# A change to a kernel

A Trainium2 kernel in raw Bass. Each change is traced through the code before it is run; then its result is given, and at the end why.

## The inputs

From the reference program:

~~~python
kernel_name = 'mk_decoder_preln_d1_seqx_r4_4040d3'
~~~

The reference program's inputs, by name, type and shape:

~~~text
x: float32 [16, 128, 256]
ctx_1024: float32 [16, 128, 256]
L0_attn_w_q: float32 [256, 256]
L0_attn_w_k: float32 [256, 256]
L0_attn_w_v: float32 [256, 256]
L0_xattn_Wq: float32 [8, 128, 256]
L0_xattn_bq: float32 [8, 128]
L0_xattn_Wk: float32 [8, 128, 256]
L0_xattn_bk: float32 [8, 128]
L0_xattn_Wv: float32 [8, 128, 256]
L0_xattn_bv: float32 [8, 128]
L0_xattn_Wc: float32 [256, 1024]
L0_xattn_bc: float32 [256]
L0_ffn_rw1: float32 [256, 256]
L0_ffn_rb1: float32 [256]
L0_ffn_rw2: float32 [256, 8]
L0_ffn_rb2: float32 [8]
L0_ffn_ew1: float32 [8, 256, 512]
L0_ffn_eb1: float32 [8, 512]
L0_ffn_ew2: float32 [8, 512, 256]
L0_ffn_eb2: float32 [8, 256]
~~~

## The kernel

This version passes the check below. Parts that the changes do not touch are left out, as marked.

~~~python
from contextlib import ExitStack
import numpy as np
import concourse.bass as bass
from concourse import mybir
F32 = mybir.dt.float32
F16 = mybir.dt.float16
BF16 = mybir.dt.bfloat16
U32 = mybir.dt.uint32
ALU = mybir.AluOpType
ACT = mybir.ActivationFunctionType
AX = mybir.AxisListType.X
P = 128
B, L, D = 16, 128, 256
GB = 4
G = B // GB
TOK = GB * L
KC = D // P
H, DH = 8, 128
# ... lines 19 to 23 left out
UP = 256.0
DOWN = 1.0 / (UP * UP)
MID = 16.0
MID_DOWN = 1.0 / (MID * UP)
ATTN_SCALE = DOWN * DOWN / float(D) ** 0.5
# ... lines 29 to 39 left out
def attention_phase(nc, shared, dram, debug_out=None):
# ... lines 41 to 44 left out
    ident, iota8 = cols["ident"], cols["iota8"]
    with ExitStack() as ctx:
# ... lines 47 to 52 left out
        room = Room(up_f[:].rearrange("p e n -> p (e n)").bitcast(F16))
        w2h, w2l = room.take(KC, 3072), room.take(KC, 3072)
        w1h, w1l = room.take(KC, 768), room.take(KC, 768)
        ch = room.take(GB, D)
        r1h, r1l = sb("r1h", [P, KC, D], F16), sb("r1l", [P, KC, D], F16)
        wch, wcl = sb("wch", [P, H, D], F16), sb("wcl", [P, H, D], F16)
# ... lines 59 to 61 left out
        bias = sb("bias", [P, 3 * H])
# ... lines 63 to 70 left out
        xg, cg = sb("xg", [P, GB, D]), room.take(GB, D)
# ... lines 72 to 74 left out
        xTh, xTl, cTh, cTl = (room.take(KC, TOK) for _ in range(4))
        nh, nl, cl = (room.take(GB, D) for _ in range(3))
# ... lines 77 to 81 left out
        kT, qT = sb("kT", [P, H, TOK]), sb("qT", [P, H, TOK])
        v2 = sb("v2", [P, GB, H * DH])
        p2, pn2, pT2 = (sb(n, [P, 2, 4, P]) for n in ("p2", "pn2", "pT2"))
        mx2, nm2, sum2, inv2 = (sb(n, [P, 2, 4]) for n in ("mx2", "nm2", "sum2", "inv2"))
        oTh, oTl = sb("oTh", [P, 2, H, P], F16), sb("oTl", [P, 2, H, P], F16)
        x1, x2 = sb("x1", [P, GB, D]), sb("x2", [P, GB, D])
        row = sb("row", [P, GB, ROW], F16)
        rTh, rTl = sb("rTh", [P, KC, TOK], F16), sb("rTl", [P, KC, TOK], F16)
# ... lines 90 to 96 left out
        wcf = qT[:, 4:8, :].rearrange("p a b -> p (a b)").rearrange("p (h d) -> p h d", h=H)
# ... lines 98 to 101 left out
        wqf = qT[:, 0:4, :].rearrange("p a b -> p (a b)").rearrange("p (c n) -> p c n", c=KC)
        tpA, tpB, pj0, pj1, sc0, sc1, ov, op = (
            bank(n) for n in ("tpA", "tpB", "pj0", "pj1", "sc0", "sc1", "ov", "op"))
        pj, sc = (pj0, pj1), (sc0, sc1)
        tpA_full, tpA_free = sem("tpA_full"), sem("tpA_free")
        tpB_full, tpB_free = sem("tpB_full"), sem("tpB_free")
        pj_full, pj_free = (sem("pj0_full"), sem("pj1_full")), (sem("pj0_free"), sem("pj1_free"))
        sc_full, sc_free = (sem("sc0_full"), sem("sc1_full")), (sem("sc0_free"), sem("sc1_free"))
        ov_full, ov_free = sem("ov_full"), sem("ov_free")
        op_full, op_free = sem("op_full"), sem("op_free")
        TPA, TPB, PJ, SC, OV, OP = 8, 7, 18, (8, 6), 2, 6
        PROJ = 14
        LAST = (SC[0] * G - 3, SC[1] * G - 2)
        const_in, w1_in, wk_in, wv_in, wq_in = (sem(n) for n in ("const_in", "w1_in", "wk_in", "wv_in", "wq_in"))
        wc_in, r_in, xg_in, cg_in, table_in, bc_in = (
            sem(n) for n in ("wc_in", "r_in", "xg_in", "cg_in", "table_in", "bc_in"))
        ready, nhalf_set = sem("ready"), sem("nhalf_set")
        w1_hi, w1_lo, w2_hi, w2_lo, r1_hi, r1_lo = (
            sem(n) for n in ("w1_hi", "w1_lo", "w2_hi", "w2_lo", "r1_hi", "r1_lo"))
        ln = {k: {s: sem(f"ln{k}_{s}") for s in ("stats", "aggr", "var", "pow", "rstd", "xn", "hi", "lo")}
              for k in (1, 2, 3)}
        c_hi, c_lo = sem("c_hi"), sem("c_lo")
# ... lines 124 to 126 left out
        max2, neg2, inv2_done, norm2, x2_done = (
            sem(n) for n in ("max2", "neg2", "inv2_done", "norm2", "x2_done"))
# ... lines 129 to 132 left out
        wc_hi, wc_lo, bv_full, bc_done, o_hi = (sem(n) for n in ("wc_hi", "wc_lo", "bv_full", "bc_done", "o_hi"))
# ... lines 134 to 139 left out
        def _(sp):
# ... lines 141 to 144 left out
            sp.dma_start(cg[:], c_t[0]).then_inc(cg_in, 16)
            sp.dma_start(wkf, w2a[:, :, 0:1024]).then_inc(wk_in, 16)
            sp.dma_start(cst[:], consts).then_inc(table_in, 16)
            sp.dma_start(bias[:], xbias).then_inc(table_in, 16)
# ... lines 149 to 152 left out
            sp.dma_start(r1f, rw1).then_inc(r_in, 16)
            sp.dma_start(rw2s[:], rw2).then_inc(r_in, 16)
            sp.dma_start(rb1s[:], rb1).then_inc(r_in, 16)
            sp.dma_start(rb2s[:], rb2.rearrange("(a n) -> a n", a=1).broadcast_to([P, E])).then_inc(r_in, 16)
            with sp.Fori(1, G) as g:
                sp.wait_ge(c_lo, g)
                sp.dma_start(cg[:], c_t[g]).then_inc(cg_in, 16)
# ... lines 160 to 164 left out
            sp.wait_ge(pj_full[0], PJ * (G - 1) + PROJ)
            sp.wait_ge(pj_full[1], PJ * (G - 1) + PROJ)
# ... lines 167 to 170 left out
            if debug_out is not None:
# ... lines 172 to 175 left out
        def _(pool):
# ... lines 177 to 181 left out
            def front(g, r=None):
                for i, dst in enumerate((qr, kr)):
                    pool.wait_ge(pj_free[0], PJ * g + i + 1)
                    pool.wait_ge(pj_free[1], PJ * g + i + 1)
                    if r is not None:
                        pool.wait_ge(max1, g)
                    pool.tensor_tensor(dst[:, 0, :], rope[:, 0, :], rope[:, 2, :], ALU.add)
                    pool.tensor_tensor(dst[:, 1, :], rope[:, 3, :], rope[:, 1, :], ALU.subtract)\
                        .then_inc(rope_add, 1)
                    if i == 0 and r is not None:
                        power(3, r)
                power(2, g)
                if r is None:
                    pool.wait_ge(bc_done, 1)
                pool.wait_ge(ln[2]["xn"], g + 1)
                pool.tensor_tensor(x1[:], x1[:], bcs[:].unsqueeze(1).to_broadcast([P, GB, D]), ALU.add)\
                    .then_inc(x1_bias, 1)
            def back(g, more):
                for n in range(8):
                    if n == 6 and more:
                        power(1, g + 1)
                    if n >= 2:
                        pool.wait_ge((tpA_full, tpB_full)[n % 2],
                                     (TPA * g + 4, TPB * g + 3)[n % 2] + (n - 2) // 2 + 1)
                    pool.wait_ge(inv2_done, 8 * g + n + 1)
                    pool.tensor_tensor(pn2[:, n % 2], p2[:, n % 2],
                                       inv2[:, n % 2, :].unsqueeze(2).to_broadcast([P, 4, P]), ALU.mult)\
                        .then_inc(norm2, 1)
            power(1, 0)
            pool.wait_ge(bc_in, 16)
            front(0)
            with pool.Fori(0, G - 1) as g:
                back(g, True)
                front(g + 1, g)
            back(G - 1, False)
            power(3, G - 1)
        @block.scalar
        def _(act):
            copy = lambda out, in_, scale=1.0: act.activation(out, in_, ACT.Copy, scale=scale)
# ... lines 221 to 231 stand in the diff
            def project(g, kind, js):
                for j in js:
                    s = j % 2
                    act.wait_ge(pj_full[s], PJ * g + 2 + 4 * kind + j // 2 + 1)
                    if kind == 1:
                        h0 = 512 * (j % 2)
                        copy(v2[:, j // 2, h0:h0 + 512], pj[s][:], DOWN).then_inc(pj_free[s], 1)
                    else:
                        out, b = ((kT, H + j), None, (qT, j))[kind]
                        act.activation(out[:, j, :], pj[s][:], ACT.Identity, bias=bias[:, b:b + 1],
                                       scale=DOWN).then_inc(pj_free[s], 1)
            def rows_high(r):
                act.wait_ge(row_out, 16 * r + 16)
                high(3, r, row[:, :, 0:D])
            def router(r, u0, u1):
                for m in range(KC):
                    act.wait_ge(sc_full[m], (u0, u1)[m] + 2)
                    act.activation(th[:, m, :], sc[m][:], ACT.Tanh, bias=rb1half[:, m:m + 1],
                                   scale=0.5 * DOWN).then_inc(r_tanh, 1)
# ... lines 251 to 253 left out
            def weights_high(i, q, src):
                act.wait_ge(q, 16)
                copy(w2h[:, :, 1024 * i:1024 * i + 1024], src, UP).then_inc(w2_hi, 1)
            def front(g, r=None):
                for i, (bank_, full, free, use) in enumerate(((ov, ov_full, ov_free, OV * g), (op, op_full, op_free, OP * g))):
                    act.wait_ge(full, use + 1)
                    copy(v1[:, 2 * i:2 * i + 2, :], bank_[:], DOWN).then_inc(free, 1)
                if r is None:
                    weights_high(1, wv_in, wvf)
                project(g, 0, range(2))
                if r is not None:
                    rows_high(r)
                project(g, 0, range(2, 4))
                if r is None:
                    weights_high(2, wq_in, wqf)
                act.wait_ge(neg1, g + 1)
                for b in range(GB):
                    last = act.activation(p1[:, b, :], sc0[:, b * P:(b + 1) * P], ACT.Exp,
                                          bias=nm1[:, b:b + 1], scale=ATTN_SCALE, accum_out=sum1[:, b:b + 1])
                last.then_inc(sc_free[0], 1)
                project(g, 0, range(4, 8))
                act.wait_ge(tpA_full, TPA * g + 3)
                copy(pT1[:], tpA[:]).then_inc(tpA_free, 1)
                if r is not None:
                    act.wait_ge(sc_full[0], SC[0] * r + 7)
                    copy(rTh[:], sc0[:].bitcast(F16)).then_inc(sc_free[0], 1)
                project(g, 1, range(4))
                if r is not None:
                    act.wait_ge(rope_add, 2 * g + 2)
                    router(r, SC[0] * r + 6, SC[1] * r + 4)
                else:
                    act.wait_ge(r_in, 64)
                    copy(r1h[:], r1f, UP).then_inc(r1_hi, 1)
                    copy(rb1half[:], rb1s[:], 0.5).then_inc(r1_hi, 1)
                    project(g, 1, range(4, 6))
                    act.wait_ge(wc_in, 16)
                    copy(wch[:], wcf, UP).then_inc(wc_hi, 1)
                high(2, g, nh[:])
                project(g, 1, range(4 if r is not None else 6, 8))
                act.wait_ge(tpA_full, TPA * g + 4)
                copy(xTh[:], tpA[:].bitcast(F16)).then_inc(tpA_free, 1)
                if r is not None:
                    gate_exp(r)
            def up_high(i):
                act.wait_ge(up_in[i], 16)
# ... lines 299 to 305 stand in the diff
                        hh = 4 * (m % 2)
                        if m >= 4:
                            act.wait_ge(op_full, OP * g + 2 + m // 2 - 1)
# ... lines 309 to 316 stand in the diff
                        up_high((4, 6, 8, 9).index(n))
                    if n >= 8:
                        continue
                    s = n % 2
                    if n >= 2:
                        act.wait_ge(norm2, 8 * g + n - 1)
                    act.wait_ge(neg2, 8 * g + n + 1)
                    for i in range(4):
                        last = act.activation(p2[:, s, i, :], sc[s][:, i * P:(i + 1) * P], ACT.Exp,
                                              bias=nm2[:, s, i:i + 1], scale=1.0,
                                              accum_out=sum2[:, s, i:i + 1])
                    last.then_inc(sc_free[s], 1)
                if more:
                    turned(g + 1, 1)
            act.wait_ge(w1_in, 16)
            copy(w1h, w1f, UP).then_inc(w1_hi, 1)
            high(1, 0, nh[:])
            act.wait_ge(cg_in, 16)
            copy(ch[:], cg[:], UP).then_inc(c_hi, 1)
            turned(0, 0)
            weights_high(0, wk_in, wkf)
            turned(0, 1)
            front(0)
            act.wait_ge(r1_hi, 2)
# ... lines 341 to 345 left out
            act.wait_ge(sc_full[0], LAST[0] + 1)
            copy(rTh[:], sc0[:].bitcast(F16)).then_inc(sc_free[0], 1)
# ... lines 348 to 350 left out
        def _(dve):
            def norm(k, n, src):
                for b in range(GB):
                    last = dve.bn_stats(stats[:, b, :], src[:, b, :])
# ... lines 355 to 361 left out
                dve.tensor_scalar(veps[:], mv[:, :, 1], EPS, None, ALU.add).then_inc(ln[k]["var"], 1)
            def normed(k, n, src):
                dve.wait_ge(ln[k]["pow"], n + 1)
                dve.tensor_scalar(rstd_up[:], rstd[:], UP, None, ALU.mult).then_inc(ln[k]["rstd"], 1)
                dve.wait_ge(ln[k]["rstd"], n + 1)
                for b in range(GB):
                    last = dve.tensor_scalar(xn[:, b, :], src[:, b, :], mv[:, b, 0:1], rstd_up[:, b:b + 1],
                                             ALU.subtract, ALU.mult)
                last.then_inc(ln[k]["xn"], 1)
            def low(k, n, hi, dst):
                dve.wait_ge(ln[k]["xn"], n + 1)
                dve.wait_ge(ln[k]["hi"], n + 1)
                dve.tensor_tensor(dst, xn[:], hi, ALU.subtract).then_inc(ln[k]["lo"], 1)
            def context_low(g):
                dve.wait_ge(c_hi, g + 1)
                dve.scalar_tensor_tensor(out=cl[:], in0=cg[:], scalar=UP, in1=ch[:], op0=ALU.mult,
                                         op1=ALU.subtract).then_inc(c_lo, 1)
            def early(g, part):
                if part == 0:
                    dve.wait_ge(xg_in, 16 * (g + 1))
# ... lines 382 to 391 stand in the diff
            def weights_low2(i, src):
                dve.wait_ge(w2_hi, i + 1)
                dve.scalar_tensor_tensor(out=w2l[:, :, 1024 * i:1024 * i + 1024], in0=src, scalar=UP,
                                         in1=w2h[:, :, 1024 * i:1024 * i + 1024], op0=ALU.mult,
                                         op1=ALU.subtract).then_inc(w2_lo, 1)
            def weights_low(i):
                dve.wait_ge(up_hi, i + 1)
                dve.scalar_tensor_tensor(out=up_l[:, 2 * i:2 * i + 2].rearrange("p e c n -> p e (c n)"),
                                         in0=up_f[:, 2 * i:2 * i + 2, :], scalar=UP,
                                         in1=up_h[:, 2 * i:2 * i + 2].rearrange("p e c n -> p e (c n)"),
                                         op0=ALU.mult, op1=ALU.subtract).then_inc(up_lo, 1)
            def rows_low(r):
                normed(3, r, x2)
                dve.wait_ge(ln[3]["xn"], r + 1)
                dve.scalar_tensor_tensor(out=base[:, bass.ds(r * GB, GB), :], in0=xn[:], scalar=1.0 / UP, in1=x2[:],
                                         op0=ALU.mult, op1=ALU.add).then_inc(base_done, 1)
                low(3, r, row[:, :, 0:D], row[:, :, D:2 * D])
            def router_turned(r, u1):
                dve.wait_ge(sc_full[1], u1 + 1)
                dve.tensor_copy(rTl[:], sc1[:].bitcast(F16)).then_inc(sc_free[1], 1)
            def router(r, u0, u1):
                for m in range(KC):
                    dve.wait_ge(r_tanh, KC * r + m + 1)
                    dve.tensor_scalar(xb[:, m, :], sc[m][:], DOWN, rb1s[:, m:m + 1], ALU.mult, ALU.add)\
                        .then_inc(sc_free[m], 1)
                    dve.wait_ge(sc_free[m], (u0, u1)[m] + 2)
                    dve.scalar_tensor_tensor(out=xb[:, m, :], in0=th[:, m, :], scalar=1.0, in1=xb[:, m, :],
                                             op0=ALU.add, op1=ALU.mult).then_inc(r_hid, 1)
            def choose(r, u0):
                dve.wait_ge(sc_full[0], u0 + 3)
                dve.scalar_tensor_tensor(out=lg[:], in0=sc0[:, 0:GB * E].rearrange("p (b e) -> p b e", b=GB),
                                         scalar=0.5, in1=rb2s[:].unsqueeze(1).to_broadcast([P, GB, E]),
                                         op0=ALU.mult, op1=ALU.add).then_inc(sc_free[0], 1)
# ... lines 425 to 443 left out
                dve.tensor_scalar(gs[:], ge[:], 1.0, None, ALU.add).then_inc(gsum, 1)
# ... lines 445 to 447 left out
                dve.tensor_tensor(g2[:], ge[:], g1[:], ALU.mult).then_inc(gate2, 1)
# ... lines 449 to 451 left out
                dve.tensor_tensor(m1[:], m1[:], g1[:].unsqueeze(2).to_broadcast([P, GB, E]), ALU.mult)
                dve.tensor_tensor(m2[:], m2[:], g2[:].unsqueeze(2).to_broadcast([P, GB, E]), ALU.mult)\
                    .then_inc(wrow, 1)
                dve.wait_ge(wrow, r + 1)
                dve.tensor_tensor(wcols, m1[:], m2[:], ALU.add).then_inc(wrow2, 1)
            def front(g, r=None):
                cosb = cosT.unsqueeze(1).to_broadcast([P, GB, P])
                sinb = sinT.unsqueeze(1).to_broadcast([P, GB, P])
                for i in range(2):
                    if r is not None or i:
                        dve.wait_ge(rope_add, 2 * g + i)
                    for half in range(2):
                        dve.wait_ge(pj_full[half], PJ * g + i + 1)
                        src = pj[half][:].rearrange("p (b t) -> p b t", b=GB)
                        dve.tensor_tensor(rope[:, 3 * half].rearrange("p (b t) -> p b t", b=GB), src, cosb, ALU.mult)
                        last = dve.tensor_tensor(rope[:, 1 + half].rearrange("p (b t) -> p b t", b=GB),
                                                 src, sinb, ALU.mult)
                        last.then_inc(pj_free[half], 1)
                    if i == 0:
                        if r is None:
                            turned(0, 1)
                            dve.tensor_copy(identb[:], ident)
# ... lines 474 to 477 left out
                if r is None:
# ... lines 479 to 481 left out
                s1 = 1 if r is None else SC[0] * r + 6
                dve.wait_ge(sc_full[0], s1)
                dve.tensor_reduce(mx1[:], sc0[:].rearrange("p (b t) -> p b t", b=GB), AX, ALU.max).then_inc(max1, 1)
                dve.wait_ge(max1, g + 1)
                dve.tensor_scalar(nm1[:], mx1[:], -ATTN_SCALE, None, ALU.mult).then_inc(neg1, 1)
                dve.wait_ge(sc_free[0], s1)
                dve.reciprocal(inv1[:], sum1[:]).then_inc(inv1_done, 1)
                if r is not None:
                    router_turned(r, SC[1] * r + 4)
# ... lines 491 to 493 left out
                for i, (bank_, full, free, use) in enumerate(((ov, ov_full, ov_free, OV * g), (op, op_full, op_free, OP * g))):
                    dve.wait_ge(full, use + 2)
                    for b in (2 * i, 2 * i + 1):
                        last = dve.scalar_tensor_tensor(out=x1[:, b, :], in0=bank_[:, (b % 2) * D:(b % 2 + 1) * D],
                                                        scalar=inv1[:, b:b + 1], in1=xg[:, b, :],
                                                        op0=ALU.mult, op1=ALU.add)
                    last.then_inc(free, 1)
                dve.wait_ge(ov_free, OV * g + 2)
                dve.wait_ge(op_free, OP * g + 2)
                norm(2, g, x1)
# ... lines 504 to 524 stand in the diff
                    s = n % 2
                    dve.wait_ge(sc_free[s], (SC[0] * g + 1, SC[1] * g)[s] + n // 2 + 1)
# ... lines 527 to 533 stand in the diff
                        dve.wait_ge(o_hi, 8 * g + m + 1)
                        dve.scalar_tensor_tensor(out=oTl[:, (m // 2) % 2, hh:hh + 4, :].rearrange("p a b -> p (a b)"),
# ... lines 536 to 575 stand in the diff
            dve.wait_ge(xg_in, 16)
            norm(1, 0, xg)
            dve.wait_ge(const_in, 16)
            dve.tensor_copy(identh[:], ident).then_inc(ready, 1)
            normed(1, 0, xg)
            low(1, 0, nh[:], nl[:])
            dve.wait_ge(w1_hi, 1)
            dve.scalar_tensor_tensor(out=w1l[:], in0=w1f, scalar=UP, in1=w1h[:], op0=ALU.mult,
                                     op1=ALU.subtract).then_inc(w1_lo, 1)
            turned(0, 0)
            context_low(0)
# ... lines 587 to 599 left out
        def _(pe):
            def transposes(bankA, bankB, hi, lo, fullA, fullB):
                for dst, src, full in ((bankA, hi, fullA), (bankB, lo, fullB)):
                    view = dst[:].bitcast(F16)
                    for c in range(KC):
                        for b in range(GB):
                            last = pe.transpose(view[:, c * TOK + b * P:c * TOK + (b + 1) * P],
                                                src(b, c), identh[:])
                    last.then_inc(full, 1)
# ... lines 609 to 613 left out
            def turn_tokens(g, after=True):
                pe.wait_ge(ln[1]["hi"], g + 1)
                pe.wait_ge(ln[1]["lo"], g + 1)
                if after:
                    pe.wait_ge(tpA_free, TPA * g)
                    pe.wait_ge(tpB_free, TPB * g)
                transposes(tpA, tpB, lambda b, c: nh[:, b, c * P:(c + 1) * P],
                           lambda b, c: nl[:, b, c * P:(c + 1) * P], tpA_full, tpB_full)
            def turn_context(g):
                pe.wait_ge(tpA_free, TPA * g + 1)
                pe.wait_ge(tpB_free, TPB * g + 1)
                pe.wait_ge(c_hi, g + 1)
                pe.wait_ge(c_lo, g + 1)
                transposes(tpA, tpB, lambda b, c: ch[:, b, c * P:(c + 1) * P],
                           lambda b, c: cl[:, b, c * P:(c + 1) * P], tpA_full, tpB_full)
            def project(g, kind, js):
                for j in js:
                    pe.wait_ge(pj_free[j % 2], PJ * g + 2 + 4 * kind + j // 2)
                    if kind == 1:
                        b, n0 = j // 2, 1024 + 512 * (j % 2)
                        last = three(pj[j % 2][:],
                                     lambda c: cTh[:, c, b * P:(b + 1) * P], lambda c: cTl[:, c, b * P:(b + 1) * P],
                                     lambda c: w2h[:, c, n0:n0 + 512], lambda c: w2l[:, c, n0:n0 + 512])
                    else:
                        n0 = 1024 * kind + P * j
                        src = (cTh, cTl) if kind == 0 else (xTh, xTl)
                        last = three(pj[j % 2][:],
                                     lambda c: w2h[:, c, n0:n0 + P], lambda c: w2l[:, c, n0:n0 + P],
                                     lambda c: src[0][:, c, :], lambda c: src[1][:, c, :])
                    last.then_inc(pj_full[j % 2], 1)
            def turn_rows(r, u0, u1):
                pe.wait_ge(ln[3]["hi"], r + 1)
                pe.wait_ge(ln[3]["lo"], r + 1)
                pe.wait_ge(sc_free[0], u0)
                pe.wait_ge(sc_free[1], u1)
# ... lines 649 to 660 stand in the diff
                    for m in range(KC):
                        last = pe.matmul(sc0[:, b * E:(b + 1) * E], xb[:, m, b * P:(b + 1) * P], rw2s[:, m, :],
                                         start=(m == 0), stop=(m == KC - 1))
                last.then_inc(sc_full[0], 1)
            def front(g, r=None):
                pe.wait_ge(tpA_free, TPA * g + 1)
                pe.wait_ge(tpB_free, TPB * g + 1)
                for i in range(4):
                    if r is None and i == 2:
                        turn_context(0)
                    if r is not None or i >= 2:
                        pe.wait_ge(pj_free[i % 2], PJ * g + i // 2)
                    three(pj[i % 2][:], lambda c: w1h[:, c, i * P:(i + 1) * P], lambda c: w1l[:, c, i * P:(i + 1) * P],
                          lambda c: xTh[:, c, :], lambda c: xTl[:, c, :]).then_inc(pj_full[i % 2], 1)
                first = ((ov, ov_full, ov_free, OV * g), (op, op_full, op_free, OP * g))
                for i, (bank_, full, free, use) in enumerate(first):
                    if r is not None:
                        pe.wait_ge(free, use)
                    for b in (2 * i, 2 * i + 1):
                        last = three(bank_[:, (b % 2) * D:(b % 2 + 1) * D],
                                     lambda c: xTh[:, c, b * P:(b + 1) * P], lambda c: xTl[:, c, b * P:(b + 1) * P],
                                     lambda c: w1h[:, c, 512:768], lambda c: w1l[:, c, 512:768])
                    last.then_inc(full, 1)
                if r is None:
                    pe.wait_ge(w2_hi, 1)
                    pe.wait_ge(w2_lo, 1)
                pe.wait_ge(tpA_free, TPA * g + 2)
                pe.wait_ge(tpB_free, TPB * g + 2)
                project(g, 0, range(4))
                pe.wait_ge(rope_add, 2 * g + 2)
                if r is None:
                    pe.wait_ge(ready, 2)
                else:
                    pe.wait_ge(sc_free[0], SC[0] * r + 5)
# ... lines 695 to 701 left out
                last.then_inc(sc_full[0], 1)
                project(g, 0, range(4, 8))
                if r is not None:
                    turn_rows(r, SC[0] * r + 6, SC[1] * r + 4)
                else:
                    pe.wait_ge(sc_free[0], 1)
                for b in range(GB):
                    last = pe.transpose(tpA[:, b * P:(b + 1) * P], p1[:, b, :], ident)
                last.then_inc(tpA_full, 1)
                if r is None:
                    pe.wait_ge(w2_hi, 2)
                    pe.wait_ge(w2_lo, 2)
                project(g, 1, range(1))
                pe.wait_ge(tpA_free, TPA * g + 3)
                for i, (bank_, full, free, use) in enumerate(first):
                    pe.wait_ge(free, use + 1)
# ... lines 718 to 720 left out
                    last.then_inc(full, 1)
                project(g, 1, range(1, 4))
                if r is not None:
                    router_hidden(r, SC[0] * r + 6, SC[1] * r + 4)
                if r is None:
                    pe.wait_ge(wc_in, 16)
                    for h in range(H):
                        last = pe.matmul(sc1[:, 0:D], bias[:, 2 * H + h:2 * H + h + 1].to_broadcast([P, P]), wcf[:, h, :],
                                         start=(h == 0), stop=(h == H - 1))
                    last.then_inc(bv_full, 1)
                project(g, 1, range(4, 8))
                pe.wait_ge(ln[2]["hi"], g + 1)
                pe.wait_ge(ln[2]["lo"], g + 1)
                transposes(tpA, tpB, lambda b, c: nh[:, b, c * P:(c + 1) * P],
                           lambda b, c: nl[:, b, c * P:(c + 1) * P], tpA_full, tpB_full)
                if r is not None:
                    logits(r, SC[0] * r + 6)
# ... lines 738 to 770 stand in the diff
                        free, use = ((tpA_free, TPA * g + 4), (tpB_free, TPB * g + 3))[m % 2]
                        pe.wait_ge(free, use + m // 2 + 1)
                        pe.wait_ge(pj_free[m % 2], PJ * g + PROJ + m // 2)
                        for i in range(4):
                            h = h0 + i
# ... lines 776 to 785 stand in the diff
                        for h in range(H):
                            for k, (o, w) in enumerate(((oTh, wch), (oTl, wch), (oTh, wcl))):
                                last = pe.matmul(op[:, 0:D], o[:, b % 2, h, :], w[:, h, :],
                                                 start=(h == 0 and k == 0), stop=(h == H - 1 and k == 2))
                        last.then_inc(op_full, 1)
                if more:
                    turn_context(g + 1)
            pe.wait_ge(ready, 1)
            turn_tokens(0, after=False)
            pe.wait_ge(w1_hi, 1)
            pe.wait_ge(w1_lo, 1)
# ... lines 797 to 807 stand in the diff
            back(G - 1, False)
            turn_rows(G - 1, *LAST)
            router_hidden(G - 1, *LAST)
            logits(G - 1, LAST[0])
SLOTS = 3
STEPS = 6
TILES = (B * L * 2 + E * (P - 1)) // P
assert TILES % SLOTS == 0 and (TILES - SLOTS) % STEPS == 0
SKIP = 8192
MC = HID // P
RW = ROW // 2
CONSTS = (("before", P), ("iota_p", P), ("iota_t", TILES), ("steps", B), ("less", E * E), ("token", B), ("iota8", E),
          ("ident", P))
def expert_phase(nc, shared, dram, out):
# ... lines 822 to 824 left out
    before, iota_p, iota_t, steps, less, token, iota8 = (cols[k] for k, _ in CONSTS[:7])
    with ExitStack() as ctx:
# ... lines 827 to 834 left out
        b2f, b2h, b2l = sb("b2f", [2, E * D]), sb("b2h", [2, E * D], F16), sb("b2l", [2, E * D], F16)
        ones2 = sb("ones2", [2, P], F16)
        hot = sb("hot", [P, 2, B, E])
        both = sb("both", [P, B, E], F16)
        beforeh, onesh = sb("beforeh", [P, P], F16), sb("onesh", [P, P], F16)
        iotah = sb("iotah", [P, P], F16)
# ... lines 841 to 847 left out
        tf, rf = sb("tf", [P, 2 * B], F16), sb("rf", [P, 2 * B], F16)
        hot_r = sb("hot_r", [P, 2 * B, P], F16)
        hot_t, pay = sb("hot_t", [P, 2 * B, TILES]), sb("pay", [P, 2 * B, TILES], F16)
# ... lines 851 to 856 left out
        xt = [sb(f"xt{s}", [P, 4, P], F16) for s in range(SLOTS)]
# ... lines 858 to 898 left out
        def _(pool):
# ... lines 900 to 914 left out
            pool.tensor_tensor(pay[:], hot_t[:], signed[:].rearrange("p k b -> p (k b)").unsqueeze(2)
                               .to_broadcast([P, 2 * B, TILES]), ALU.mult).then_inc(pay_done, 1)
# ... lines 917 to 927 left out
        def _(act):
            act.wait_ge(small_in, 32)
            act.activation(b2f[:], b2f[:], ACT.Copy, scale=UP).then_inc(b2_up, 1)
# ... lines 931 to 934 left out
            with act.Fori(0, TILES // SLOTS) as i:
                for s in range(SLOTS):
                    e = act.value_load(texp_i[0:1, bass.ds(i * SLOTS + s, 1)], min_val=0, max_val=E - 1)
                    act.wait_ge(h_full, i * SLOTS + s + 1)
                    for m in range(MC):
                        last = act.activation(hT[s][:, m, :], hb[s][:, m * P:(m + 1) * P], ACT.Silu,
                                              bias=b1[:, bass.ds(e * MC + m, 1)], scale=DOWN)
# ... lines 942 to 950 left out
        def _(dve):
# ... lines 952 to 963 left out
            done(dve.tensor_tensor(both[:], hot[:, 0], hot[:, 1], ALU.add))
            dve.memset(ones2[:], 1.0 / UP)
            dve.tensor_copy(iotah[:], iota_p)
            for k in range(2):
                ins = dve.tensor_scalar(signed[:, k, :], token, 1.0 - 2.0 * k, None, ALU.mult)
# ... lines 969 to 973 left out
            done(dve.tensor_reduce(ntiles[:], over[:], AX, ALU.add))
            done(dve.tensor_tensor(mixed[:], ntiles[:].unsqueeze(1).to_broadcast([P, E, E]),
                                   less.rearrange("p (a b) -> p a b", a=E), ALU.mult))
            done(dve.tensor_reduce(first[:], mixed[:], AX, ALU.add))
            done(dve.tensor_scalar(first_s[:], first[:], float(P), None, ALU.mult))
            done(dve.tensor_tensor(place[:], rank[:, 0:B * E].rearrange("p (b e) -> p b e", b=B),
                                   first_s[:].unsqueeze(1).to_broadcast([P, B, E]), ALU.add))
            done(dve.tensor_tensor(placed[:].rearrange("p k b e -> p k (b e)"),
                                   hot[:].rearrange("p k b e -> p k (b e)"),
                                   place[:].rearrange("p b e -> p (b e)").unsqueeze(1).to_broadcast([P, 2, B * E]),
                                   ALU.mult))
            done(dve.tensor_reduce(slot[:], placed[:].rearrange("p k b e -> p (k b) e"), AX, ALU.add))
# ... lines 986 to 998 left out
            done(dve.scalar_tensor_tensor(out=mag[:], in0=inv[:], scalar=-1.0, in1=inv[:], op0=ALU.mult, op1=ALU.max))
            dve.tensor_scalar(src_row[:], mag[:], -1.0, 0.0, ALU.add, ALU.max).then_inc(idx_done, 1)
            done(dve.tensor_tensor(last_t[:], first[:], ntiles[:], ALU.add))
            done(dve.tensor_tensor(below[:], last_t[:].unsqueeze(1).to_broadcast([P, TILES, E]),
                                   iota_t.unsqueeze(2).to_broadcast([P, TILES, E]), ALU.is_le))
            done(dve.tensor_reduce(texp[:], below[:], AX, ALU.add))
# ... lines 1005 to 1007 left out
            dve.tensor_scalar(size[:], mag[:], -1.0, None, ALU.add)
            dve.tensor_scalar(isneg[:], inv[:], 0.0, float(B * L), ALU.is_lt, ALU.mult)
            done(dve.tensor_scalar(iszero[:], inv[:], 0.0, float(SKIP), ALU.is_equal, ALU.mult))
            done(dve.tensor_tensor(dsum[:], size[:], isneg[:], ALU.add))
            dve.tensor_tensor(dst_row[:], dsum[:], iszero[:], ALU.add).then_inc(dst_done, 1)
            def take(t, s, after=True):
                e = dve.value_load(texp_i[0:1, bass.ds(t, 1)], min_val=0, max_val=E - 1)
                dve.wait_ge(tp_full, t + 1)
                dve.tensor_copy(xt[s][:].rearrange("p a b -> p (a b)"), tp[:].bitcast(F16)[:, 0:4 * P])
# ... lines 1017 to 1019 left out
            def weigh(t, s, n, after=True):
# ... lines 1021 to 1023 left out
                dve.tensor_scalar(ys[s][:], yb[s][:, 0:D], gate[s][:], None, ALU.mult).then_inc(y_free, 1)
# ... lines 1025 to 1038 left out
            for g in range(G):
                b = slice(g * GB, (g + 1) * GB)
                dve.wait_ge(z_in[g], 32)
                dve.tensor_tensor(z[:, 0, b], z[:, 0, b], z[:, 1, b], ALU.add).then_inc(summed, 1)
                dve.wait_ge(summed, g + 1)
                dve.tensor_tensor(z[:, 0, b], z[:, 0, b], base[:, b, :], ALU.add).then_inc(fin_done, 1)
        @block.tensor
        def _(pe):
# ... lines 1047 to 1061 left out
            def turn(t, s, n):
                pe.wait_ge(gathered[s], 16 * n)
                pe.wait_ge(tp_free, t)
                g = got[s][:].bitcast(F16)
                v = tp[:].bitcast(F16)
# ... lines 1067 to 1134 left out
def build(nc, a, out):
    shared = {"rows": nc.dram_tensor("rows", [B * L, ROW // 2], U32, kind="Internal").ap(),
              "picked": nc.dram_tensor("picked", [2 * B * L, D], F32, kind="Internal").ap()}
    with ExitStack() as ctx:
        for name, shape, dt in (("base", [P, B, D], F32), ("eidx", [P, B, 2], F32),
                                ("dc", [P, sum(n for _, n in CONSTS)], F32), ("identh", [P, P], F16),
                                ("up_f", [P, E, KC * HID], F32), ("up_h", [P, E, KC, HID], F16),
                                ("up_l", [P, E, KC, HID], F16)):
# ... lines 1143 to 1166 left out
def kernel(**inputs):
# ... lines 1168 to 1191 left out
    for name, a in data.items():
        arrays["in_" + name] = np.ascontiguousarray(a)
        aps[name] = nc.dram_tensor("in_" + name, a.shape, mybir.dt.from_np(a.dtype), kind="ExternalInput").ap()
    out = nc.dram_tensor("out", [B, L, D], F32, kind="ExternalOutput").ap()
# ... lines 1196 to 1198 left out
~~~

## The check

Each version is built for the chip and then run in the instruction-level simulator with its race detector on. The run must end, and the outputs must be finite and agree with the reference within bounds. A version can fail by a data race, a semaphore race, a deadlock, NaN or inf, wrong values, a read of memory that it has not written, or a refusal by the build. The simulator fills memory that was never written with NaN and refuses most reads of bytes that still belong to an earlier tile.

## Change 1, to the kernel above

~~~diff
--- before.py
+++ after.py
@@ -221,11 +221,13 @@
             def high(k, n, dst):
                 act.wait_ge(ln[k]["xn"], n + 1)
                 copy(dst, xn[:]).then_inc(ln[k]["hi"], 1)
-            def early(g):
-                act.wait_ge(tpA_full, TPA * (g - 1) + 4)
-                high(1, g, nh[:])
-                act.wait_ge(cg_in, 16 * (g + 1))
-                copy(ch[:], cg[:], UP).then_inc(c_hi, 1)
+            def early(g, part):
+                if part == 0:
+                    act.wait_ge(cg_in, 16 * (g + 1))
+                    copy(ch[:], cg[:], UP).then_inc(c_hi, 1)
+                else:
+                    act.wait_ge(tpA_full, TPA * (g - 1) + 4)
+                    high(1, g, nh[:])
             def turned(g, part):
                 act.wait_ge(tpA_full, TPA * g + 1 + part)
                 copy((xTh, cTh)[part][:], tpA[:].bitcast(F16)).then_inc(tpA_free, 1)
@@ -299,7 +301,7 @@
                 copy(up_h[:, 2 * i:2 * i + 2].rearrange("p e c n -> p e (c n)"), up_f[:, 2 * i:2 * i + 2, :],
                      UP).then_inc(up_hi, 1)
             def back(g, more):
-                project(g, 2, range(6))
+                project(g, 2, range(5))
                 for n in range(8 + 4):
                     if n >= 4:
                         m = n - 4
@@ -309,8 +311,8 @@
                         act.wait_ge(pj_full[m % 2], PJ * g + PROJ + m // 2 + 1)
                         copy(oTh[:, (m // 2) % 2, hh:hh + 4, :].rearrange("p a b -> p (a b)"), pj[m % 2][:], MID)\
                             .then_inc(o_hi, 1)
-                    if more and n == 10:
-                        early(g + 1)
+                    if more and n in (4, 9):
+                        early(g + 1, n // 9)
                     if more and n == 11:
                         turned(g + 1, 0)
                     if not more and n in (4, 6, 8, 9):
@@ -382,10 +384,11 @@
                     norm(1, g, xg)
                 elif part == 1:
                     normed(1, g, xg)
+                elif part == 2:
+                    context_low(g)
                 else:
                     dve.wait_ge(tpB_full, TPB * (g - 1) + 3)
                     low(1, g, nh[:], nl[:])
-                    context_low(g)
             def turned(g, part):
                 dve.wait_ge(tpB_full, TPB * g + 1 + part)
                 dve.tensor_copy((xTl, cTl)[part][:], tpB[:].bitcast(F16)).then_inc(tpB_free, 1)
@@ -504,21 +507,20 @@
                 normed(2, g, x1)
                 if r is not None:
                     router(r, SC[0] * r + 6, SC[1] * r + 4)
-                else:
+                low(2, g, nh[:], nl[:])
+                dve.wait_ge(tpB_full, TPB * g + 3)
+                dve.tensor_copy(xTl[:], tpB[:].bitcast(F16)).then_inc(tpB_free, 1)
+                if r is None:
                     dve.wait_ge(r1_hi, 1)
                     dve.scalar_tensor_tensor(out=r1l[:], in0=r1f, scalar=UP, in1=r1h[:], op0=ALU.mult,
                                              op1=ALU.subtract).then_inc(r1_lo, 1)
                     dve.wait_ge(bv_full, 1)
                     dve.wait_ge(bc_in, 16)
                     dve.tensor_tensor(bcs[:], bcs[:], sc1[:, 0:D], ALU.add).then_inc(bc_done, 1)
-                low(2, g, nh[:], nl[:])
-                if r is None:
                     dve.wait_ge(wc_hi, 1)
                     dve.scalar_tensor_tensor(out=wcl[:], in0=wcf, scalar=UP, in1=wch[:], op0=ALU.mult,
                                              op1=ALU.subtract).then_inc(wc_lo, 1)
-                dve.wait_ge(tpB_full, TPB * g + 3)
-                dve.tensor_copy(xTl[:], tpB[:].bitcast(F16)).then_inc(tpB_free, 1)
-                if r is not None:
+                else:
                     choose(r, SC[0] * r + 6)
             def back(g, more):
                 def sums(n):
@@ -527,7 +529,32 @@
                     if n >= 2:
                         dve.wait_ge(norm2, 8 * g + n - 1)
                     dve.reciprocal(inv2[:, s, :], sum2[:, s, :]).then_inc(inv2_done, 1)
+                def transposed(m):
+                    full, free, src = ((tpA_full, tpA_free, tpA), (tpB_full, tpB_free, tpB))[m % 2]
+                    dve.wait_ge(full, ((TPA * g + 4), (TPB * g + 3))[m % 2] + m // 2 + 1)
+                    if m >= 2:
+                        dve.wait_ge(pj_full[m % 2], PJ * g + PROJ + m // 2)
+                    dve.tensor_copy(pT2[:, m % 2].rearrange("p a b -> p (a b)"), src[:]).then_inc(free, 1)
                 for n in range(8 + 5):
+                    if n < 8:
+                        s = n % 2
+                        dve.wait_ge(sc_full[s], (SC[0] * g + 1, SC[1] * g)[s] + n // 2 + 1)
+                        dve.tensor_reduce(mx2[:, s, :], sc[s][:].rearrange("p (b t) -> p b t", b=4), AX, ALU.max)\
+                            .then_inc(max2, 1)
+                        dve.wait_ge(max2, 8 * g + n + 1)
+                        dve.tensor_scalar(nm2[:, s, :], mx2[:, s, :], -1.0, None, ALU.mult).then_inc(neg2, 1)
+                    if n == 0:
+                        for j in (5, 6, 7):
+                            dve.wait_ge(pj_full[j % 2], PJ * g + 10 + j // 2 + 1)
+                            dve.tensor_scalar(qT[:, j, :], pj[j % 2][:], DOWN, bias[:, j:j + 1],
+                                              ALU.mult, ALU.add).then_inc(pj_free[j % 2], 1)
+                            if j == 6:
+                                sums(0)
+                        transposed(0)
+                    if 2 <= n <= 8:
+                        sums(n - 1)
+                    if 3 <= n < 10:
+                        transposed(n - 2)
                     if 4 <= n < 12:
                         m = n - 4
                         hh = 4 * (m % 2)
@@ -536,40 +563,17 @@
                                                  in0=pj[m % 2][:], scalar=MID,
                                                  in1=oTh[:, (m // 2) % 2, hh:hh + 4, :].rearrange("p a b -> p (a b)"),
                                                  op0=ALU.mult, op1=ALU.subtract).then_inc(pj_free[m % 2], 1)
-                    if n == 1:
-                        sums(0)
-                    if n < 8:
-                        s = n % 2
-                        dve.wait_ge(sc_full[s], (SC[0] * g + 1, SC[1] * g)[s] + n // 2 + 1)
-                        dve.tensor_reduce(mx2[:, s, :], sc[s][:].rearrange("p (b t) -> p b t", b=4), AX, ALU.max)\
-                            .then_inc(max2, 1)
-                        dve.wait_ge(max2, 8 * g + n + 1)
-                        dve.tensor_scalar(nm2[:, s, :], mx2[:, s, :], -1.0, None, ALU.mult).then_inc(neg2, 1)
-                    if n == 0:
-                        for j in (6, 7):
-                            dve.wait_ge(pj_full[j % 2], PJ * g + PROJ)
-                            dve.tensor_scalar(qT[:, j, :], pj[j % 2][:], DOWN, bias[:, j:j + 1],
-                                              ALU.mult, ALU.add).then_inc(pj_free[j % 2], 1)
-                    if 2 <= n <= 8:
-                        sums(n - 1)
-                    if 2 <= n < 10:
-                        m = n - 2
-                        full, free, src = ((tpA_full, tpA_free, tpA), (tpB_full, tpB_free, tpB))[m % 2]
-                        dve.wait_ge(full, ((TPA * g + 4), (TPB * g + 3))[m % 2] + m // 2 + 1)
-                        if m >= 2:
-                            dve.wait_ge(pj_full[m % 2], PJ * g + PROJ + m // 2)
-                        dve.tensor_copy(pT2[:, m % 2].rearrange("p a b -> p (a b)"), src[:]).then_inc(free, 1)
-                    if n >= 6 and n % 2 == 0:
-                        b = (n - 6) // 2
+                    if n in (7, 9, 11, 12):
+                        b = (7, 9, 11, 12).index(n)
                         if b == 0:
                             dve.wait_ge(x1_bias, g + 1)
                         dve.wait_ge(op_full, OP * g + 2 + b + 1)
                         dve.scalar_tensor_tensor(out=x2[:, b, :], in0=op[:, 0:D], scalar=MID_DOWN, in1=x1[:, b, :],
                                                  op0=ALU.mult, op1=ALU.add).then_inc(op_free, 1)
-                    if more and n in (5, 7, 9):
-                        early(g + 1, (n - 5) // 2)
-                    if more and n in (10, 12):
-                        turned(g + 1, (n - 10) // 2)
+                    if more and n in (4, 6, 8, 10):
+                        early(g + 1, (n - 4) // 2)
+                    if more and n in (11, 12):
+                        turned(g + 1, n - 11)
                     if not more and n in (6, 8, 10, 11):
                         weights_low((6, 8, 10, 11).index(n))
                 dve.wait_ge(op_free, OP * (g + 1))
@@ -649,12 +653,15 @@
                 transposes(sc0, sc1, lambda b, c: row[:, b, c * P:(c + 1) * P],
                            lambda b, c: row[:, b, D + c * P:D + (c + 1) * P], sc_full[0], sc_full[1])
             def router_hidden(r, u0, u1):
+                pe.wait_ge(r1_hi, 2)
+                pe.wait_ge(r1_lo, 1)
                 pe.wait_ge(sc_free[0], u0 + 1)
                 pe.wait_ge(sc_free[1], u1 + 1)
                 for m in range(KC):
                     three(sc[m][:], lambda c: r1h[:, c, m * P:(m + 1) * P], lambda c: r1l[:, c, m * P:(m + 1) * P],
                           lambda c: rTh[:, c, :], lambda c: rTl[:, c, :]).then_inc(sc_full[m], 1)
             def logits(r, u0):
+                pe.wait_ge(r_in, 64)
                 pe.wait_ge(r_hid, KC * (r + 1))
                 pe.wait_ge(sc_free[0], u0 + 2)
                 for b in range(GB):
@@ -738,33 +745,39 @@
             def back(g, more):
                 pe.wait_ge(tpA_free, TPA * g + 4)
                 pe.wait_ge(tpB_free, TPB * g + 3)
-                project(g, 2, range(6))
+                project(g, 2, range(5))
+                def turn_quad(m):
+                    dst, full, free, use = ((tpA, tpA_full, tpA_free, TPA * g + 4),
+                                            (tpB, tpB_full, tpB_free, TPB * g + 3))[m % 2]
+                    pe.wait_ge(norm2, 8 * g + m + 1)
+                    pe.wait_ge(free, use + m // 2)
+                    for i in range(4):
+                        last = pe.transpose(dst[:, i * P:(i + 1) * P], pn2[:, m % 2, i, :], ident)
+                    last.then_inc(full, 1)
                 for n in range(8 + 4):
                     if n < 8:
                         s, b, h0 = n % 2, n // 2, 4 * (n % 2)
                         t = slice(b * P, (b + 1) * P)
-                        if n != 1:
+                        if n == 1:
+                            pe.wait_ge(bc_done, 1)
+                        else:
                             pe.wait_ge(sc_free[s], (SC[0] * g + 1, SC[1] * g)[s] + n // 2)
                         pe.matmul(sc[s][:], identb[:],
                                   masks[:, 1 + 2 * (n % 2):3 + 2 * (n % 2), :].unsqueeze(2).to_broadcast([P, 2, 2, P]),
                                   start=True, stop=True, skip_group_check=True)
+                        if n == 0:
+                            pe.wait_ge(pj_free[1], PJ * g + 12)
                         for i in range(4):
                             last = pe.matmul(sc[s][:, i * P:(i + 1) * P], qT[:, h0 + i, t], kT[:, h0 + i, t],
                                              start=False, stop=True, skip_group_check=True)
                         last.then_inc(sc_full[s], 1)
                     if n == 0:
-                        project(g, 2, range(6, 8))
+                        project(g, 2, range(5, 8))
+                        turn_quad(0)
                         pe.wait_ge(pj_free[0], PJ * g + PROJ)
                         pe.wait_ge(pj_free[1], PJ * g + PROJ)
-                    if 2 <= n < 10:
-                        m = n - 2
-                        dst, full, free, use = ((tpA, tpA_full, tpA_free, TPA * g + 4),
-                                                (tpB, tpB_full, tpB_free, TPB * g + 3))[m % 2]
-                        pe.wait_ge(norm2, 8 * g + m + 1)
-                        pe.wait_ge(free, use + m // 2)
-                        for i in range(4):
-                            last = pe.transpose(dst[:, i * P:(i + 1) * P], pn2[:, m % 2, i, :], ident)
-                        last.then_inc(full, 1)
+                    if 4 <= n < 10:
+                        turn_quad(n - 2)
                     if 3 <= n < 11:
                         m = n - 3
                         b, h0 = m // 2, 4 * (m % 2)
@@ -776,10 +789,14 @@
                             last = pe.matmul(pj[m % 2][:, i * P:(i + 1) * P], v2[:, b, h * DH:(h + 1) * DH],
                                              pT2[:, m % 2, i, :], start=True, stop=True)
                         last.then_inc(pj_full[m % 2], 1)
-                    if n == 10 and more:
+                    if n == 3:
+                        turn_quad(1)
+                    if n == 11 and more:
                         turn_tokens(g + 1)
-                    if n >= 5 and n % 2 == 1:
-                        b = (n - 5) // 2
+                    if n in (6, 8, 10, 11):
+                        b = (6, 8, 10, 11).index(n)
+                        if b == 0:
+                            pe.wait_ge(wc_lo, 1)
                         for k in range(2):
                             pe.wait_ge(pj_free[k], PJ * g + PROJ + b + 1)
                         pe.wait_ge(op_free, OP * g + 2 + b)
@@ -797,11 +814,6 @@
             front(0)
             pe.wait_ge(w2_hi, 3)
             pe.wait_ge(w2_lo, 3)
-            pe.wait_ge(wc_lo, 1)
-            pe.wait_ge(bc_done, 1)
-            pe.wait_ge(r_in, 64)
-            pe.wait_ge(r1_hi, 2)
-            pe.wait_ge(r1_lo, 1)
             with pe.Fori(0, G - 1) as g:
                 back(g, True)
                 front(g + 1, g)
~~~

### Trace

1. Hunks in order.
- ACT `early` splits: part 0 does `ch`/`c_hi`, part 1 does `high(1)` into `nh`.
- ACT `back`: `project(g, 2, range(5))`; `early` at n = 4 and 9.
- DVE `early`: `context_low` becomes part 2, `low(1)` part 3.
- DVE `front`: `low(2)` and the `xTl` copy (`tpB_free`) move ahead of `r1l`, `bcs`, `wcl`.
- DVE `back`: order of max, sums, transposed, `oTl`, x2 changes; j = 5 joins 6 and 7.
- PE `router_hidden`/`logits` gain `r1_hi`, `r1_lo`, `r_in` waits.
- PE `back`: `range(5)`, `turn_quad`, a `bc_done` wait at n = 1, a `pj_free[1]` wait at n = 0, `turn_tokens` at n = 11, op matmuls at n = 6, 8, 10, 11, `wc_lo` at b = 0.
- PE main: five waits after `front(0)` removed.

2. ACT and DVE `early`. Is `ch` overwritten while PE still turns it? For g+1 the copy is at n = 4 of `back(g)`. ACT already passed `turned(g, 1)`, which waits `tpA_full` at TPA*g+2, so the read is over. `cl` is written at DVE n = 8, after DVE's own `turned(g, 1)`. `cg` is refilled by SP on `c_lo`, and `cg_in` at 16*(g+1) guards it. `xn` is written at DVE n = 6. ACT reads it at n = 9 after `ln[1]["xn"]`, and DVE `low` at n = 10 waits for `hi`. Nothing here conflicts.

3. Projection counts for slots 0 and 1, g = 0. Rope uses give 2, kind 0 gives 6, kind 1 gives 10. In kind 2, j = 0, 2, 4, 6 bring slot 0 to 11, 12, 13, 14, and j = 1, 3, 5, 7 bring slot 1 likewise. DVE waits `10 + j // 2 + 1`: j = 5 gives 13, j = 6 and 7 give 14. These match.
   ACT increments `pj_free[1]` for j = 3 (12) and DVE for j = 5 (13). PE issues j = 5 only after 12, so the increments are ordered.
   Score n = 0 reads `qT[:, 0:4]`: j = 0, 2 are covered by PE's wait of 12 on slot 0 before j = 4, and j = 1, 3 by the new `pe.wait_ge(pj_free[1], PJ * g + 12)`. Score n = 1 reads heads 4 to 7 after both PROJ waits.

4. DVE/PE/ACT/Pool cycle, first trips. PE n = 0: score 0, project 5 to 7, `turn_quad(0)` waiting `norm2` 1. DVE n = 0: max, neg, j = 5, j = 6, `sums(0)`, j = 7, `transposed(0)`. `sums(0)` needs exp 0, which needs only `neg2` 1. PE j = 7 needs slot 1 at 13, from DVE j = 5, which comes earlier. No cycle.
   PE n = 3: score 3, PV of m = 0 (`tpA_free` from `transposed(0)`), then `turn_quad(1)` with `norm2` 2 from `sums(1)` at DVE n = 2. DVE n = 3 then takes `transposed(1)`.

5. Middle and last trips. PE n = 6: op b = 0 needs m = 0, 1, released at DVE n = 4 and 5; DVE takes x2 b = 0 at n = 7. PE n = 8 needs m = 3, released at DVE n = 7. ACT m = 4 waits for `op_full` of b = 0 before overwriting the `oTh` slot, and m = 6 for b = 1.
   At the end, `turn_tokens` on PE n = 11 needs `tpA_free` and `tpB_free` through quad 7 (DVE n = 9) and `lo` (DVE n = 10). Op b = 3 needs m = 7 (DVE n = 11), which precedes `turned(g+1, 0)`. `turn_context` then follows. This order can finish.

6. The removed PE waits. `r1_hi`, `r1_lo`, `r_in` reappear where `r1h`, `r1l`, `rw2s` are first read. `bc_done` reappears at n = 1 before `sc1` is overwritten, which guards DVE's read of `sc1[:, 0:D]`. `wc_lo` reappears at op b = 0, before `wcl` is read by PE.
   Did the early `wc_lo` also protect something else? `wcl` is computed from `wcf`, and `wcf = qT[:, 4:8, :]...`. So `wc_lo` was also the signal that DVE had finished reading those bytes of `qT`.

7. Who overwrites `qT[:, 4:8]` first? In `back(0)`, ACT `project(0, 2, range(5))` reaches j = 4: `act.activation(out[:, j, :], ...)` with `out = qT`. It writes 512 floats per partition, exactly heads 0 and 1 of `wcf` (256 floats each). Its wait is `pj_full[0]` at 13, set by PE.
   PE before that job waits `w2_hi` 3, `w2_lo` 3, `tpA_free` 4, `tpB_free` 3 and `pj_free[0]` 12. DVE's `tpB_free` 3 increment belongs to the `xTl` copy, which this diff places before `r1l`, `bcs` and `wcl`. In the former order that copy came after `wcl`, and PE also held `wc_lo`. Both links are gone.

8. Could another link order DVE's `wcl` read before ACT's j = 4 write? `bc_done` precedes `wcl` on DVE and is waited only at PE n = 1, later than j = 4. `neg2` is waited by ACT only after `project`. `w2_lo` 3 is raised by `weights_low2`; the printed tail of DVE `front` from `normed(2, ...)` on holds no such call after `wcl`, and the step before `back` on DVE gives no other signal. ACT's own `r1_hi` 2 is its own increment.
   ACT lines 341 to 345 are left out; a `wc_lo` wait there would close this, but none is printed.
   For j = 5, 6, 7 the writer is DVE itself, behind its own wait for `max2`, which a DVE job after `wcl` raises, so only j = 4 is exposed. `wch` is read by ACT earlier on ACT, and PE's read of `wcf` for `bv_full` precedes PE's j = 4 job.

9. Does timing save it? DVE needs `r1l` (512 elements), `bcs` and `wcl` (2048 elements) after the `tpB_free` increment, while PE runs five projections. DVE may well finish first, so values may be right. That is speed, not order: the Trainium skill's architecture page says engines run in parallel and synchronize only through semaphores. A race detector sees a read on DVE and a write on ACT over `qT[:, 4, :]` with no path between them.

10. Remaining: `xTl` copied earlier in `front` still follows `tpB_full` TPB*g+3. Its old readers, PE's w1 products, ended before that transpose on PE. The qT slots 0 to 3 alias `wqf`, still guarded by `w2_lo` 3.

11. Weighing: counts, slots and the wait graph hold, and no deadlock appears. The one open place is the `wcf`/`qT[:, 4, :]` overlap in the first group, unordered on every schedule by the printed lines. The forecast is a data race there; the reservation is the unseen ACT lines.

Verdict before the run: it fails with a data race (chance of passing: 14 in 100).

### Result

The version failed with a data race.

~~~text
RaceCondition: Single-core race (core 0)
WRITE(qT) without proper synchronization with prior op READ(qT) which is DVE instruction #59, but this WRITE is only synchronized with DVE instructions through #56.
Prior Instruction I-744 : DVE TensorScalarPtr wait:S[wc_hi]>=1 out=[dt.float16@wcl_set:[[2048, 128], [1, 2048]]] in=[dt.float32@qT_set+2048:[[4096, 128], [1, 2048]], 256, dt.float16@wch_set:[[2048, 128], [1, 2048]]] op0=AluOpType.mult reverse0=False op1=AluOpType.subtract reverse1=False apply_transpose=False is_tensor_scalar_addr=False is_scalar_tensor_tensor=True is_tensor_tensor_scan=False negate_second_output=False  update:S[wc_lo]++1
Current Instruction I-328 : ACT Activation wait:S[pj0_full]>=R[Activation_tmp_325] out=[dt.float32@qT_set+2048:[[4096, 128], [1, 512]]] in=[dt.float32@pj0_set:[[512, 128], [1, 512]], dt.float32@bias_set+4:[[24, 128], [1, 1]], 0.0000152587890625, 0] func=ActivationFunctionType.Identity  update:S[pj0_free]++1
~~~

## Trying a fix

Step 7 found this: the message's READ, DVE #59 with `update:S[wc_lo]++1`, is the `wcl` job on `wcf`; its WRITE, ACT I-328 at `qT_set+2048` behind `pj0_full`, is j = 4. ACT is synchronized only through #56 and needs `wc_lo` at 1 before that write.

~~~diff
--- before.py
+++ after.py
@@ -302,5 +302,7 @@
                      UP).then_inc(up_hi, 1)
             def back(g, more):
-                project(g, 2, range(5))
+                project(g, 2, range(4))
+                act.wait_ge(wc_lo, 1)
+                project(g, 2, range(4, 5))
                 for n in range(8 + 4):
                     if n >= 4:
~~~

ACT now waits for the completed `wcl` read before its first write to `qT[:, 4, :]`; later groups pass the same count at once. DVE needs only `wc_hi`, `bv_full` and earlier signals for `wcl`, all raised before this wait, so no cycle arises. Projection order and counts stay the same. The reservation is a second overlap in the left-out aliases, or a fault in the reordered loops, which the early stop may have hidden. Chance of passing: 88 in 100.

The patched version passed the check.

The run confirms that the wait closes the reported race and that no further race or deadlock stops this version in the simulator; it was not run on a chip. The patch cures the fault and keeps the reordered loops. It gives up, in the first group alone, the overlap of ACT's j = 4 copy with the `wcl` job. The same wait on PE before its j = 4 job would also give the order, through `pj_full[0]`; that version was not run.

## Why change 1 failed

Where one engine reads bytes that another engine later overwrites through a view sharing them, semaphores must order the write after the completed read. Writes on the reading engine itself, DVE's j = 5, 6 and 7 here, come behind its own wait for `max2`, which a DVE job after `wcl` raises. Before the change two links gave that order: the `xTl` copy came after `wcl` on DVE, and PE held `pe.wait_ge(wc_lo, 1)` before `back`.

The Trainium skill's architecture page says engines synchronize only through semaphores, so a chip could also form `wcl` from overwritten weights (not run).

The trace in hindsight. The forecast was right. Step 7 decided it, with step 8 finding no other link. Two side remarks in step 8 are false. "`wch` is read by ACT earlier on ACT": ACT writes `wch` and reads `wcf`, in `copy(wch[:], wcf, UP)`. `bc_done` "is waited only at PE n = 1": Pool's first `front` also has `pool.wait_ge(bc_done, 1)`. Neither alters the finding, because `bc_done` is raised before `wcl`. Step 8 left open ACT's omitted lines before `back`, and its `w2_lo` claim rested partly on printed lines alone; the result settles that no link there covers the read. The patched version passed with the rest of the reordering in place, which agrees with the counts and the wait graph of steps 2 to 5.

To carry over. When a wait is moved closer to the buffer it is named for, or a signalling copy is moved earlier, list every other buffer it ordered, including staging views that share bytes with a later output, and find what now orders each overwrite.
